# A change to a kernel

A Trainium2 kernel in Tile for eight cores. Each change is traced through the code before it is run; then its result is given, and at the end why.

## The inputs

From the reference program:

~~~python
kernel_name = 'mk_flamingo_gated_d2_seqx_r8_33f818'
~~~

The reference program's inputs, by name, type and shape, before any split over the cores:

~~~text
x: bfloat16 [64, 64, 128]
ctx_1024: bfloat16 [64, 64, 128]
g_xattn: bfloat16 [2]
g_ffn: bfloat16 [2]
L0_xattn_Wg: bfloat16 [128, 8]
L0_xattn_bg: bfloat16 [8]
L0_xattn_W1: bfloat16 [8, 128, 512]
L0_xattn_b1: bfloat16 [8, 512]
L0_xattn_W2: bfloat16 [8, 512, 128]
L0_xattn_b2: bfloat16 [8, 128]
L0_ffn_gate_w: bfloat16 [32, 128]
L0_ffn_gate_bias: bfloat16 [32]
L0_ffn_w_gate: bfloat16 [32, 64, 128]
L0_ffn_w_up: bfloat16 [32, 64, 128]
L0_ffn_w_down: bfloat16 [32, 128, 64]
L0_ffn_sh_gate: bfloat16 [128, 128]
L0_ffn_sh_up: bfloat16 [128, 128]
L0_ffn_sh_down: bfloat16 [128, 128]
L1_xattn_W_Q: bfloat16 [128, 128]
L1_xattn_b_Q: bfloat16 [128]
L1_xattn_W_K: bfloat16 [128, 128]
L1_xattn_b_K: bfloat16 [128]
L1_xattn_W_V: bfloat16 [128, 128]
L1_xattn_b_V: bfloat16 [128]
L1_xattn_W_O: bfloat16 [128, 128]
L1_xattn_b_O: bfloat16 [128]
L1_ffn_W1: bfloat16 [512, 128]
L1_ffn_b1: bfloat16 [512]
L1_ffn_W2: bfloat16 [128, 512]
L1_ffn_b2: bfloat16 [128]
~~~

## The kernel

This version passes the check below. Parts that the changes do not touch are left out, as marked.

~~~python
import contextlib
import concourse.bass as bass
import concourse.tile as tile
from concourse import mybir
from concourse.kernels.custom_comms.mesh import tile_mesh_allgather_device
BF = mybir.dt.bfloat16
HF = mybir.dt.float16
F32 = mybir.dt.float32
ALU = mybir.AluOpType
ACT = mybir.ActivationFunctionType
AX = mybir.AxisListType
GROUPS = [list(range(8))]
BIG = 3.0e38
NH = 2
TH = 2
HT = 256
LEAD = 6000.0
TICK, PHASE = 3413.0, 1850.0
PLA, PLB = "CCCCCCCC", "CCCCCCCC"
LEADG = 3000.0
LEAD3 = 0.0
LEAD4 = 0.0
NM = 5
NB = 4
class Bank:
    def __init__(self, vid, shadow, steps=()):
        self.vid, self.shadow, self.steps = vid, shadow, steps
    def _step(self, method, *args, **kw):
        return Bank(self.vid, getattr(self.shadow, method)(*args, **kw), self.steps + ((method, args, kw),))
    def __getitem__(self, key):
        return self._step("__getitem__", key)
    def __getattr__(self, name):
        if name in ("rearrange", "bitcast", "unsqueeze", "broadcast_to"):
            return lambda *args, **kw: self._step(name, *args, **kw)
        return getattr(self.shadow, name)
    def real(self, bank):
        for method, args, kw in self.steps:
            bank = getattr(bank, method)(*args, **kw)
        return bank
class Engine:
    def __init__(self, sched, name, eng):
        self.sched, self.name = sched, name
    def __getattr__(self, method):
        def call(*args, **kw):
            self.sched.add([(self.name, method)], args, kw)
        return call
class Schedule:
    LAT = {"PE": 200, "DVE": 130, "ACT": 140, "POOL": 90, "SP": 60}
    SELF = {"PE": 0, "DVE": 127, "ACT": 110, "POOL": 101, "SP": 0}
    TABLE = {"Silu": "silu", "Exp": "exp", "Gelu": "gelu"}
    def __init__(self, engines):
        self.engines = engines
        self.ops, self.hist, self.nv, self.kind, self.lead, self.parts = [], {}, 0, {}, 0.0, None
    def bank(self, shadow, kind):
        self.nv += 1
        self.kind[self.nv] = kind
        return Bank(self.nv, shadow)
# ... lines 58 to 61 left out
        row = 1
# ... lines 63 to 103 left out
    @contextlib.contextmanager
    def fuse(self):
        self.parts = []
        yield
        parts, self.parts = self.parts, None
        self.record(parts)
    def add(self, alts, args, kw):
        alts = [(x[0], x[1], x[2] if len(x) > 2 else kw) for x in alts]
        if self.parts is not None:
            self.parts.append((alts, args))
        else:
            self.record([(alts, args)])
    def record(self, parts):
# ... lines 117 to 119 left out
        for alts, args in parts:
# ... lines 121 to 148 left out
            else:
                for e, m, k in alts:
                    x = op["alts"].setdefault(e, [0, []])
                    x[0] = max(x[0], self.cost(e, m, k, w + r))
                    x[1].append((m, args, k))
            if eng == "PE":
                op["weight"] += kw["out"].free_size() * kw["lhsT" if "lhsT" in kw else "in_"].partition_size() / 128
            acc = method == "matmul" and not kw["start"]
            for ap, wr in [(a, False) for a in r] + [(a, True) for a in w]:
                b = self.box(ap)
                if method == "matmul" and wr and kw["start"]:
                    b = (b[0] // 32 * 32, -(-b[1] // 32) * 32, 0, 1 << 20)
                vid = getattr(ap, "vid", None)
                if vid:
                    op["vids"].add(vid)
                me.append((vid or ap.tensor.name, b, wr, acc and wr))
        pe = op["eng"] == "PE"
        for name, b, wr, ac in me:
            for j, b2, wr2, ac2 in self.hist.get(name, []):
                bank = name in self.kind and (self.ops[j]["eng"] == "PE") != pe
                if (wr or wr2) and not (ac and ac2) and b[0] < b2[1] and b2[0] < b[1] and (bank or (b[2] < b2[3] and b2[2] < b[3])):
                    op["pred"][j] = True
        for name, b, wr, ac in me:
            self.hist.setdefault(name, []).append((i, b, wr, ac))
        self.ops.append(op)
    def lat(self, a, ea, eb):
        if a["dma"]:
            return 900
        return self.SELF[ea] if ea == eb else self.LAT[ea]
    def run(self, banks, pools):
# ... lines 179 to 181 left out
        for op in ops:
            for j in op["pred"]:
                succ[j].append(op["i"])
            for v in op["vids"]:
                uses[v] = uses.get(v, 0) + 1
# ... lines 187 to 197 left out
        for op in ops:
            if not left[op["i"]]:
                for e in op["alts"]:
                    avail[e].append(op["i"])
        dma_free = hw_free = 0.0
        table = None
        order = []
        held, idle, place = {}, {b: 0.0 for b in range(len(banks))}, {}
        count = {}
        lane, nd = [0.0] * 8, 0
        def claim(i):
            need = [v for v in ops[i]["vids"] if v not in place]
            if not need:
                return 0.0, []
            allowed, keep = pools[self.kind[need[0]]]
            can = sorted((idle[b], b) for b in allowed if b in idle)
            if len(can) < len(need) + keep:
                return None
            return can[len(need) - 1][0], list(zip(need, [b for _, b in can]))
        while len(order) < len(ops):
            best = None
            for e, lst in avail.items():
                cand, short = [], []
                for i in lst:
                    cl = claim(i)
                    if cl is None:
                        short.append(i)
                        continue
                    t = max(free[e], ready[i], cl[0])
                    if ops[i]["table"] and ops[i]["table"] != table:
                        t += 1283
                    alts = ops[i]["alts"]
                    if len(alts) > 1:
                        mine = t + alts[e][0]
                        if any(max(free[x] + sum(ops[j]["alts"][x][0] for j in avail[x] if prio[j] > prio[i] and ready[j] <= t and (x == "DVE" or len(ops[j]["alts"]) == 1)),
                                   ready[i]) + alts[x][0] < mine for x in alts if x != e):
                            continue
                    cand.append((t, i, cl[1]))
                if short:
                    top = max(short, key=lambda i: prio[i])
# ... lines 238 to 245 left out
            op = ops[i]
            if op["table"]:
                table = op["table"]
            for x in op["alts"]:
                avail[x].remove(i)
# ... lines 251 to 258 left out
            free[e] = end = t + dur
            if op["dma"] and e == "POOL":
                free[e] = t + 510
                end = max(dma_free, t + 1500) + op["dma"] + 3000
# ... lines 263 to 274 left out
            for v in op["vids"]:
                uses[v] -= 1
                held[v] = max(held.get(v, 0.0), end + self.LAT[e])
                if not uses[v]:
                    idle[place[v]] = held[v]
            order.append(i)
            for k in succ[i]:
                left[k] -= 1
                if not left[k]:
                    for x in ops[k]["alts"]:
                        avail[x].append(k)
                    ready[k] = max((ops[j]["end"] + 0 for j in ops[k]["pred"] if "end" in ops[j]), default=0.0)
                ready[k] = max(ready[k], end + self.lat(op, e, ops[k]["eng"]))
            op["end"] = end
        real = lambda a: a.real(banks[place[a.vid]][:]) if isinstance(a, Bank) else a
# ... lines 290 to 294 left out
def input_shard_spec():
    ax = ("core_a", "core_b", "hbm")
    return {"x": (ax, None, None), "ctx_1024": (ax, None, None)}
def kernel(tc, ins, outs):
# ... lines 299 to 301 left out
    with contextlib.ExitStack() as st:
        cst = st.enter_context(tc.sbuf_pool(name="cst", bufs=1))
        pp = st.enter_context(tc.psum_pool(name="pp", bufs=1))
        banks = [pp.tile([128, 512], F32, name="ps%d" % i, tag="ps%d" % i) for i in range(8)]
        turn = {}
        sch = Schedule({"DVE": nc.vector, "ACT": nc.scalar, "POOL": nc.gpsimd, "PE": nc.tensor, "SP": nc.sync})
        V, S, G, PE, SP = [Engine(sch, n, e) for n, e in sch.engines.items()]
        def bank(kind, dt=F32):
            b = sch.bank(banks[0][:], kind)
            return b if dt == F32 else b.bitcast(dt)
        big = bigt = lambda dt=F32: bank("big", dt)
        sm = lambda dt=F32: bank("sm", dt)
        ya = lambda: bank("ya")
        def yacc():
            return ya()[:, 0:HT].rearrange("p (t d) -> p t d", d=128)
        def c(shape, dt, name):
            return cst.tile(shape, dt, name=name, tag=name)
        works = {}
        def w(shape, dt, name, bufs=2):
            k = turn.get(name, 0)
            turn[name] = k + 1
            key = "%s_%d" % (name, k % bufs)
            if key not in works:
                works[key] = c(shape, dt, key)
            return works[key]
        man = contextlib.ExitStack()
        man.enter_context(tc.manual_schedule(engines=None))
# ... lines 329 to 335 left out
        brow = c([1, 4, 128], BF, "brow")
        SP.dma_start(out=brow[0:1, 0, 0:8], in_=ins["L0_xattn_bg"].unsqueeze(0))
        w1 = c([128, 8, 512], BF, "w1")
        w1p = c([128, 8, 512], HF, "w1p")
        for g in range(4):
            SP.dma_start(out=w1[:, 2 * g:2 * g + 2, :], in_=ins["L0_xattn_W1"][2 * g:2 * g + 2].rearrange("e d f -> d e f"))
        G.dma_start(out=w1p[127:128, :, :], in_=ins["L0_xattn_b1"].unsqueeze(0))
        kx = c([128, NH * NB, 2, 2, 64], HF, "kx")
        vb = c([128, 64, 2, 9], HF, "vb")
        selc = c([128, 2, 2], F32, "selc")
        msc = c([128, 4], F32, "msc")
# ... lines 347 to 349 left out
        bqe = c([1, 2, 4, 2, 16], BF, "bqe")
        nmx = [c([128, 2, 4, 32], HF, "nmx%d" % h) for h in range(NH)]
        onesl = c([1, 512], BF, "onesl")
        onesrow = c([1, 128], BF, "onesrow")
        def make_identity_(t):
            V.memset(t[:], 0.0)
            G.affine_select(out=t[:], in_=t[:], compare_op=ALU.not_equal, fill=1.0, base=0, pattern=[[-1, 128]], channel_multiplier=1)
        dummy = c([128, 2], F32, "dummy")
        V.memset(dummy[:], 0.0)
        warm = c([128, 512], HF, "warm")
        V.memset(warm[:].bitcast(F32), 0.0)
        V.memset(onesrow[:], 1.0)
        V.memset(onesl[:], 1.0)
        V.memset(bke[:], 0.0)
        V.memset(bqe[:], 0.0)
        S.activation(out=dummy[:, 1:2], in_=dummy[:, 0:1], func=ACT.Silu)
        ident = c([128, 128], BF, "ident")
        make_identity_(ident)
        tm = c([128, 128], BF, "tm")
        G.affine_select(out=tm[:], in_=ident[:], compare_op=ALU.not_equal, fill=-1.0, base=-127, pattern=[[0, 128]], channel_multiplier=1)
        identh = c([128, 128], HF, "identh")
        make_identity_(identh)
        mhalf = c([128, TH], F32, "mhalf")
        V.memset(mhalf[:], -0.5)
# ... lines 374 to 397 left out
        for wT, n in ((wgT, "w_gate"), (wuT, "w_up")):
            flip(wT[:, 0:2048].unsqueeze(1), ins["L0_ffn_" + n].rearrange("e i d -> (e i) d"))
        for wT, m in ((wgT, "sh_gate"), (wuT, "sh_up")):
            flip(wT[:, 2048:2176].unsqueeze(1), ins["L0_ffn_" + m])
        flip(wdT[:, 16:17, :], ins["L0_ffn_sh_down"])
        f1r = c([128, 512], BF, "f1r")
        flip(f1r[:].unsqueeze(1), ins["L1_ffn_W1"])
        f2r = c([128, 512], BF, "f2r")
        flip(f2r[:].rearrange("p (c e) -> p c e", c=4), ins["L1_ffn_W2"])
        def wd_prep():
            for k in range(4):
                G.tensor_copy(out=wdc[:, 4 * k:4 * k + 4, :], in_=wdn[:].rearrange("p (q c) -> p c q", c=16)[:, 4 * k:4 * k + 4, :])
            flip(wdT[:, 0:16, :], wdc[:].rearrange("p c q -> p (c q)"))
        wd_prep()
        def small_loads():
            G.dma_start(out=g_s[:, 0:2], in_=ins["g_xattn"].partition_broadcast(128))
            G.dma_start(out=gw_s[0:32, :], in_=ins["L0_ffn_gate_w"])
            G.dma_start(out=g_s[:, 2:4], in_=ins["g_ffn"].partition_broadcast(128))
            G.dma_start(out=gb_s[:], in_=ins["L0_ffn_gate_bias"].partition_broadcast(128))
            G.dma_start(out=gw_s[32:36, :], in_=ins["L1_ffn_b1"].rearrange("(c p) -> c p", p=128))
            for be, n in ((bke, "b_K"), (bqe, "b_Q")):
                for e in range(2):
                    G.dma_start(out=be[0:1, e, :, 0, :], in_=ins["L1_xattn_" + n].rearrange("(g e c) -> e g c", g=4, e=2)[e].unsqueeze(0))
            for i, n in ((3, "xattn_b_V"), (1, "xattn_b_O"), (2, "ffn_b2")):
                G.dma_start(out=brow[0:1, i, :], in_=ins["L1_" + n].unsqueeze(0))
        small_loads()
        ev_dve = lambda o, i: V.tensor_copy(out=o, in_=i)
        ev_act = lambda o, i: S.copy(out=o, in_=i)
        ev_any = lambda o, i: sch.add([("DVE", "tensor_copy"), ("ACT", "copy")], (), dict(out=o, in_=i))
        ev_q = lambda o, i, b: sch.add([("DVE", "tensor_scalar", dict(out=o, in0=i, scalar1=b, scalar2=None, op0=ALU.add)),
                                        ("ACT", "activation", dict(out=o, in_=i, func=ACT.Identity, bias=b))], (), None)
        ev_k = lambda o, i, m, b: sch.add([("ACT", "activation", dict(out=o, in_=i, func=ACT.Identity, scale=m, bias=b)),
                                           ("DVE", "tensor_scalar", dict(out=o, in0=i, scalar1=m, scalar2=b, op0=ALU.mult, op1=ALU.add))], (), None)
        mult = lambda **kw: sch.add([("DVE", "tensor_tensor"), ("POOL", "tensor_tensor")], (), dict(op=ALU.mult, **kw))
        NT = NH * TH
        wps = ya()
        def keep_warm(n):
            for _ in range(n):
                PE.matmul(out=wps[:], lhsT=warm[:, 0:128], rhs=warm[:], start=True, stop=True)
# ... lines 437 to 440 left out
        lnk = [0]
        def ln_stats(src, pieces=False):
            stt = stp[lnk[0] % 4]
            lnk[0] += 1
            mv = w([128, TH, 2], F32, "bnmv", 3)
            rs = w([128, TH], F32, "bnrs", 3)
            for t in range(TH):
                V.bn_stats(out=stt[:, t, 0:6], in_=src[:, t, :])
            for t in range(TH):
                V.bn_aggr(out=mv[:, t, :], in_=stt[:, t, :])
            G.tensor_tensor(out=rs[:], in0=mv[:, :, 1], in1=mhalf[:], op=ALU.pow)
            return mv, rs
        def ln_norm(src, st_, one=False):
            mv, rs = st_
            xh = w([128, TH, 128], HF, "xh")
            for t in range(TH):
                V.tensor_scalar(out=xh[:, t, :], in0=src[:, t, :], scalar1=mv[:, t, 0:1], scalar2=rs[:, t:t + 1],
                                                                                    op0=ALU.subtract, op1=ALU.mult)
            if one:
                V.memset(xh[:, :, 127:128], 1.0)
            return xh
        def tpose(srcs, get=None):
            dt = srcs[0].dtype
            idt = ident if dt == BF else identh
            p = (get or sm)(dt)
            pv = p[:].rearrange("p (n m) -> p n m", m=128)
            k, m = srcs[0].shape
            for i, s_ in enumerate(srcs):
                PE.transpose(out=pv[0:m, i, 0:k], in_=s_, identity=idt[0:k, 0:k])
            return pv[0:m, 0:len(srcs), 0:k]
        def ln_T(xh, get=None):
            return tpose([xh[:, t, :] for t in range(TH)], get)
        def ln_ev(ps, nm, ev):
            xT = w([128, TH, 128], HF, "xT" + nm)
            ev(xT[:], ps)
            return xT[:].rearrange("p t m -> p (t m)")
# ... lines 477 to 480 left out
        for t in range(NT):
            PE.matmul(out=lgv[:, t, :], lhsT=ctxT[:, 0, HT * (t // TH) + t % TH:HT * (t // TH + 1):2], rhs=wg_s[:], start=True, stop=False)
            PE.matmul(out=lgv[:, t, :], lhsT=onesrow[:], rhs=brow[0:1, 0, 0:8], start=False, stop=True)
        xh1 = [None, None]
        xh1[0] = ln_norm(x_s[:, 0, :, :], st1[0], True)
        def fold(e):
            p = big()
            PE.matmul(out=p[:], lhsT=tm[:], rhs=w1[:, e, :], start=True, stop=True)
            ev_any(w1p[0:127, e, :], p[0:127, :])
        lg = c([128, NT, 8], F32, "lg")
        V.tensor_copy(out=lg[:], in_=lgv)
# ... lines 492 to 494 left out
        V.tensor_copy(out=m8b[:, :, 0:2], in_=m8[:, :, 0:2])
        sm2 = c([128, NT], F32, "sm2")
        V.tensor_tensor(out=sm2[:], in0=m8[:, :, 0], in1=m8[:, :, 1], op=ALU.add)
        ex = c([128, NT, 8], F32, "ex")
        V.scalar_tensor_tensor(out=ex[:], in0=sm2[:].unsqueeze(2).broadcast_to([128, NT, 8]), scalar=-0.5, in1=lg[:], op0=ALU.mult, op1=ALU.add)
        S.activation(out=ex[:], in_=ex[:], func=ACT.Tanh)
        lgr = c([128, NT, 8], F32, "lgr")
        for t in range(NT):
            V.match_replace(out=lgr[:, t, :], in_to_replace=m8b[:, t, :], in_values=lg[:, t, :], imm_value=-BIG)
        msk = c([128, NT, 8], F32, "msk")
        V.tensor_tensor(out=msk[:], in0=lg[:], in1=lgr[:], op=ALU.not_equal)
        V.scalar_tensor_tensor(out=msk[:], in0=ex[:], scalar=1.0, in1=msk[:], op0=ALU.add, op1=ALU.mult)
        xT1 = [None, None]
        p = ln_T(xh1[0])
        xT1[0] = ln_ev(p, "1", ev_dve)
        c1r = c([128, NT, 8, 16], HF, "c1r")
        V.tensor_scalar(out=c1r[:], in0=msk[:].unsqueeze(3).broadcast_to([128, NT, 8, 16]), scalar1=0.5, scalar2=None, op0=ALU.mult)
        cb1 = c([128, NT, 128], HF, "cb1")
        p = tpose([c1r[:, t, :, :].rearrange("p e r -> p (e r)") for t in range(NT)])
        ev_any(cb1[:], p)
        for e in range(8):
            fold(e)
        xh1[1] = ln_norm(x_s[:, 1, :, :], st1[1], True)
        p = ln_T(xh1[1])
        xT1[1] = ln_ev(p, "1", ev_any)
        keep_warm(1)
        tg = c([128, 4], F32, "tg")
        G.memset(wke[:], 0.0)
        G.memset(wqe[:], 0.0)
        for h in range(NH):
            G.memset(nmx[h][:], 0.0)
        sv_ = selc[:].rearrange("p e h -> p (e h)")
        G.tensor_tensor(out=sv_, in0=ident[:, 16:20], in1=ident[:, 52:56], op=ALU.add)
        G.tensor_tensor(out=sv_, in0=sv_, in1=ident[:, 88:92], op=ALU.add)
        G.tensor_tensor(out=sv_, in0=sv_, in1=ident[:, 124:128], op=ALU.add)
        G.memset(vb[:], 0.0)
        for hh in range(2):
            G.memset(vb[64 * hh:64 * hh + 64, :, hh, 8:9], 1.0)
        w1f = w1p[:].rearrange("p e f -> p (e f)")
        def table(func, after, lead=1e6):
            sch.lead = lead
            S.activation(out=dummy[:, 1:2], in_=after, func=func)
            sch.lead = 0.0
        every = [c([128, 8, TH * 128], BF, "every%d" % h) for h in range(NH)]
        x1 = c([128, NH, TH, 128], F32, "x1")
        def moe1(h, plan):
            yv = yacc()
            cb = cb1[:, h * TH:(h + 1) * TH, :].rearrange("p t m -> p (t m)").unsqueeze(1).broadcast_to([128, 2, HT])
            pend = []
            def second():
                q, hs = pend.pop(0)
                for f in range(2):
                    for t in range(TH):
                        PE.matmul(out=yv[:, t, :], lhsT=hs[:, f, t * 128:(t + 1) * 128], rhs=w2[:, 2 * q + f, :], start=False,
                                  stop=(q == 15 and f == 1), skip_group_check=True)
            fin = []
            def finish():
                a, b = fin.pop(0)
                mult(out=a[:], in0=b[:], in1=cb)
            for q in range(16):
                hp = big()
                hv = hp[:].rearrange("p (f t) -> p f t", f=2)
                for f in range(2):
                    PE.matmul(out=hv[:, f, :], lhsT=w1f[:, 2 * q + f::32], rhs=xT1[h], start=True, stop=True)
                if q == 1:
                    for t in range(TH):
                        PE.matmul(out=yv[:, t, :], lhsT=cb1[:, h * TH + t, :], rhs=b2r[:], start=(t == 0), stop=False, skip_group_check=True)
                hs = w([128, 2, HT], HF, "hs", 16)
                old = len(fin)
                if plan[q] == "D":
                    V.scalar_tensor_tensor(out=hs[:], in0=hv, scalar=0.0, in1=cb, op0=ALU.max, op1=ALU.mult)
                else:
                    hr = w([128, 2, HT], HF, "hr", 12)
                    S.activation(out=hr[:], in_=hv, func=ACT.Relu)
                    if True:
                        fin.append((hs, hr))
                yield
                if old:
                    finish()
                pend.append((q, hs))
                if len(pend) > 4:
                    second()
# ... lines 577 to 583 left out
            for t in range(TH):
                if h == 1 and t == 1:
                    for k in range(NH):
                        G.tensor_copy(out=every[k][:, 0, 0:2], in_=x1[:, 1, 0, 0:2])
                V.scalar_tensor_tensor(out=x1[:, h, t, :], in0=yv[:, t, :], scalar=tg[:, 0:1], in1=x_s[:, h, t, :], op0=ALU.mult, op1=ALU.add)
        x2 = c([128, NH, TH, 128], F32, "x2")
        gwT = c([128, 36], BF, "gwT")
        def prep2():
            ev_act(gwT[:].unsqueeze(1), tpose([gw_s[:]], bigt))
            yield
        gbh = c([128, 32], F32, "gbh")
        V.tensor_scalar(out=gbh[:], in0=gb_s[:], scalar1=0.5, scalar2=None, op0=ALU.add)
        def gate2(h, out):
# ... lines 597 to 610 left out
            for t in range(TH):
                PE.matmul(out=lv[:, t, :], lhsT=xT[:, t * 128:(t + 1) * 128], rhs=gwT[:, 0:32], start=True, stop=True)
            out.append(xT)
            yield
            sc = w([128, TH, 32], F32, "sc")
            S.activation(out=sc[:], in_=lv, func=ACT.Tanh, scale=0.5)
            yield
            sb = w([128, TH, 32], F32, "sb")
            V.scalar_tensor_tensor(out=sb[:], in0=sc[:], scalar=0.5, in1=gbh[:].unsqueeze(1).broadcast_to([128, TH, 32]), op0=ALU.mult, op1=ALU.add)
            V.tensor_scalar(out=sc[:], in0=sc[:], scalar1=0.5, scalar2=0.5, op0=ALU.mult, op1=ALU.add)
            yield
            sv = sb[:].rearrange("p t (g a b) -> p (t g) a b", a=2, b=2)
            NG = TH * 8
# ... lines 624 to 651 left out
            V.tensor_tensor(out=mk[:].rearrange("p t (g a) -> p (t g) a", a=4), in0=sb[:].rearrange("p t (g a) -> p (t g) a", a=4),
                            in1=gr[:].rearrange("p t g -> p (t g)").unsqueeze(2).broadcast_to([128, NG, 4]), op=ALU.mult)
            yield
            e8 = w([128, TH, 8], F32, "e8")
# ... lines 656 to 663 left out
            yield
            V.tensor_tensor(out=er[:], in0=er[:], in1=sc[:], op=ALU.mult)
            yield
            s2 = w([128, TH], F32, "s2")
            V.tensor_reduce(out=s2[:], in_=er[:], axis=AX.X, op=ALU.add)
            yield
            V.tensor_scalar(out=s2[:], in0=s2[:], scalar1=1e-20, scalar2=0.4, op0=ALU.add, op1=ALU.mult)
            yield
            V.reciprocal(out=s2[:], in_=s2[:])
            yield
            c2r = w([128, TH, 32, 4], HF, "c2r")
            V.tensor_tensor(out=c2r[:], in0=er[:].unsqueeze(3).broadcast_to([128, TH, 32, 4]), in1=s2[:].unsqueeze(2).unsqueeze(3).broadcast_to([128, TH, 32, 4]), op=ALU.mult)
            yield
            p = tpose([c2r[:, t, :, :].rearrange("p e r -> p (e r)") for t in range(TH)])
            yield
            yield
            cb2 = w([128, TH, 128], HF, "cb2")
            ev_dve(cb2[:], p)
            out.append(cb2[:].rearrange("p t m -> p (t m)").unsqueeze(1).broadcast_to([128, 2, HT]))
        def moe2(h, xT, cb2, plan, last=None):
            yv = yacc()
# ... lines 685 to 687 left out
            def second():
                oi, c0, n, aw = pend.pop(0)
                for k in range(n):
                    for t in range(TH):
                        PE.matmul(out=yv[:, t, :], lhsT=aw[:, k, t * 128:(t + 1) * 128], rhs=wdT[:, c0 + k, :],
                                  start=(oi == 0 and k == 0 and t == 0), stop=(oi == 8), skip_group_check=True)
            def finish():
                a, b, d = fin.pop(0)
                (V.tensor_tensor(out=a[:], in0=b, in1=d[:], op=ALU.mult) if isinstance(b, Bank) else mult(out=a[:], in0=b, in1=d[:]))
            for oi, (c0, c1_) in enumerate(order):
                n = c1_ - c0
                guv = [bank("m%d" % h)[:].rearrange("p (k t) -> p k t", k=2) for _ in range(2)]
                for i, wT in enumerate((wgT, wuT)):
                    for k in range(n):
                        PE.matmul(out=guv[i][:, k, :], lhsT=(wT[:, c0 + k:2048:16] if c0 < 16 else wT[:, 2048:2176]), rhs=xT, start=True, stop=True)
                sg = w([128, 2, HT], HF, "sg", 11)
                S.activation(out=sg[:, 0:n, :], in_=guv[0][:, 0:n, :], func=ACT.Silu)
                if oi == 8 and last is not None:
                    last(sg)
                aw = w([128, 2, HT], HF, "aw", 11)
                if c0 == 16:
                    yield
                    V.tensor_tensor(out=aw[:, 0:n, :], in0=guv[1][:, 0:n, :], in1=sg[:, 0:n, :], op=ALU.mult)
                    yield
                else:
                    av = w([128, 2, HT], HF, "av", 11)
                    how = plan[oi - 1]
                    if how == "C":
                        uh = w([128, 2, HT], HF, "uh", 11)
                        S.copy(out=uh[:], in_=guv[1])
                    yield
                    if len(fin) > 1:
                        finish()
                        yield
                    mult(out=av[:], in0=(uh if how == "C" else sg)[:], in1=cb2)
                    fin.append((aw, guv[1], av) if how == "M" else (aw, av[:], sg))
                    yield
                pend.append((oi, c0, n, aw))
                if len(pend) > 3:
                    second()
# ... lines 728 to 734 left out
            for t in range(TH):
                V.scalar_tensor_tensor(out=x2[:, h, t, :], in0=yv[:, t, :], scalar=tg[:, 2:3], in1=x1[:, h, t, :], op0=ALU.mult, op1=ALU.add)
        cdup = c([128, 8, 2, 64], BF, "cdup")
        G.tensor_copy(out=cdup[:], in_=ctxT[:].rearrange("p a (b k) -> p b a k", k=64).broadcast_to([128, 8, 2, 64]))
        def prep3a():
            for wt, i in ((wke, 0), (wqe, 2)):
                G.tensor_copy(out=wt[:, :, :, 0, :], in_=wqkvo[:, i, :].rearrange("p (g e c) -> p e g c", g=4, e=2))
            V.tensor_reduce(out=msc[:], in_=ident[:].rearrange("p (g x d) -> p x g d", x=4, d=8), axis=AX.XY, op=ALU.add)
        bcol = c([128, 4], F32, "bcol")
        kb = c([128, 2, 2], F32, "kb")
        bvb = c([128, 128], BF, "bvb")
        obb = c([128, 2, 128], F32, "obb")
        def prep3b():
            bp = big()
            for i, be in enumerate((bke, bqe)):
                for e in range(2):
                    PE.matmul(out=bp[:, 2 * i + e:2 * i + e + 1], lhsT=be[0:1, e].rearrange("p g z c -> p (g z c)"), rhs=onesl[:, 0:1],
                              start=(i + e == 0), stop=True, skip_group_check=True)
            V.tensor_copy(out=bcol[:], in_=bp[:, 0:4])
            for e in range(2):
                V.scalar_tensor_tensor(out=kb[:, e, :], in0=msc[:, 0:2], scalar=bcol[:, e:e + 1], in1=selc[:, e, :], op0=ALU.mult, op1=ALU.add)
            bp = big()
            PE.matmul(out=bp[:, 0:128], lhsT=brow[0:1, 3, :], rhs=onesrow[:], start=True, stop=True)
            ev_any(bvb[:], bp[:, 0:128])
            bp = big()
            PE.matmul(out=bp[:, 0:128], lhsT=bvb[:], rhs=wqkvo[:, 3, :], start=True, stop=False, skip_group_check=True)
            PE.matmul(out=bp[:, 0:128], lhsT=onesrow[:], rhs=brow[0:1, 1, :], start=False, stop=True, skip_group_check=True)
            PE.matmul(out=bp[:, 128:256], lhsT=onesrow[:], rhs=brow[0:1, 2, :], start=False, stop=True, skip_group_check=True)
            for i in range(2):
                S.activation(out=obb[:, i, :], in_=bp[:, 128 * i:128 * i + 128], func=ACT.Copy, scale=tg[:, 2 * i + 1:2 * i + 2])
        def prep3():
            prep3a()
            prep3b()
            yield
            for e in range(2):
                kp = big()
                PE.matmul(out=kp[:], lhsT=wke[:, e].rearrange("p g z c -> p (g z c)"), rhs=ctxT[:, 0, :], start=True, stop=True)
                yield
                yield
                for i in range(2):
                    ev_k(kx[:, :, e, i, :], kp[:].rearrange("p (b k) -> p b k", k=64), msc[:, i:i + 1], kb[:, e, i:i + 1])
                    yield
                    yield
            for b4 in range(2):
                vp = big()
                for b in range(4):
                    bb = b4 * 4 + b
                    PE.matmul(out=vp[:, b * 128:(b + 1) * 128], lhsT=cdup[:, bb].rearrange("p a k -> p (a k)"), rhs=wqkvo[:, 1, :],
                              start=(b == 0), stop=(b == 3), skip_group_check=True)
                vv = vp[:].rearrange("p (bj h d) -> p bj h d", bj=32, h=2)
                yield
                for hh in range(2):
                    S.copy(out=vb[64 * hh:64 * hh + 64, b4 * 32:(b4 + 1) * 32, hh, 0:8], in_=vv[64 * hh:64 * hh + 64, :, hh, :])
                yield
        x3 = c([128, NH, TH, 128], F32, "x3")
        x2b = c([128, NH, TH, 128], F32, "x2b")
        x3b = c([128, NH, TH, 128], F32, "x3b")
        def attn_q(h, out):
            xv = x2[:, h, :, :]
            G.tensor_tensor(out=x2b[:, h], in0=xv, in1=obb[:, 0:1].broadcast_to([128, TH, 128]), op=ALU.add)
            qps = ya()
            qpv = qps[:].rearrange("p (e m) -> p e m", e=2)
            st_ = ln_stats(xv)
            yield
            yield
            xh = ln_norm(xv, st_)
            yield
            p = ln_T(xh)
            yield
            xT = ln_ev(p, "3", ev_dve)
            yield
            xb = xT.rearrange("p (t b j) -> p b t j", t=TH, b=NB)
            for e in range(2):
                PE.matmul(out=qpv[:, e, :], lhsT=wqe[:, e].rearrange("p g z c -> p (g z c)"), rhs=xb, start=(e == 0), stop=False, skip_group_check=True)
            yield
            q0 = w([128, 2, NB, 64], HF, "q0")
            for e in range(2):
                ev_q(q0[:, e].rearrange("p b q -> p (b q)"), qpv[:, e], bcol[:, 2 + e:3 + e])
            yield
            nm = w([128, 2, 4, 4], HF, "nm")
            for g0 in (0, 2):
                sps = [big() for g in range(2)]
                for e in range(2):
                    for a in range(2):
                        with sch.fuse():
                            for b in (2 * a, 2 * a + 1):
                                for g in (g0, g0 + 1):
                                    PE.matmul(out=sps[g - g0][64 * (b % 2):64 * (b % 2) + 64, (2 * a + e) * 128:(2 * a + e + 1) * 128],
                                              lhsT=q0[32 * g:32 * g + 32, e, b, :], rhs=kx[32 * g:32 * g + 32, h * NB + b, e].rearrange("p i k -> p (i k)"),
                                              start=True, stop=True, skip_group_check=True, tile_position=(32 * g, 64 * (b % 2)))
                yield
                for g in (g0, g0 + 1):
                    V.tensor_reduce(out=nm[:, :, g, :], in_=sps[g - g0][:].rearrange("p (a x k) -> p a x k", a=2, k=64), axis=AX.X, op=ALU.max, negate=True)
                    yield
            for g in ():
                V.tensor_reduce(out=nm[:, :, g, :], in_=sps[g][:].rearrange("p (a x k) -> p a x k", a=2, k=64), axis=AX.X, op=ALU.max, negate=True)
                yield
            V.tensor_copy(out=nmx[h][:, :, :, 16:32], in_=nm[:].rearrange("p a g x -> p a (g x)").unsqueeze(2).broadcast_to([128, 2, 4, 16]))
            yield
            for e in range(2):
                for bp in range(2):
                    PE.matmul(out=qpv[:, e, bp * 128:(bp + 1) * 128], lhsT=nmx[h][:, bp].rearrange("p g x -> p (g x)"), rhs=identh[:],
                              start=False, stop=True, skip_group_check=True)
            yield
            qx = w([128, 2, NB, 64], HF, "qx")
            for e in range(2):
                ev_q(qx[:, e].rearrange("p b q -> p (b q)"), qpv[:, e], bcol[:, 2 + e:3 + e])
            out.append(qx)
            yield
        def attn_s(h, qx):
            cT = w([128, TH, NB, 32], HF, "cT")
            cs = big()
            for g0 in (0, 2):
                sps = [big() for g in range(2)]
                for b in range(NB):
                    for e in range(2):
                        with sch.fuse():
                            for g in (g0, g0 + 1):
                                PE.matmul(out=sps[g - g0][:].rearrange("p (a e b q) -> p a e b q", a=2, e=2, b=2)[:, b // 2, e, b % 2, :],
                                          lhsT=kx[32 * g:32 * g + 32, h * NB + b, e].rearrange("p i k -> p (i k)"),
                                          rhs=qx[32 * g:32 * g + 32, e, b, :], start=True, stop=True, skip_group_check=True, tile_position=(32 * g, 0))
                yield
                for g in (g0, g0 + 1):
                    pT = w([128, 2, 2, 2, 64], HF, "pT", 8)
                    S.activation(out=pT[:].rearrange("p a e b q -> p (a e b q)"), in_=sps[g - g0][:], func=ACT.Exp, scale=float(8.0 ** -0.5))
                    if h == 1 and g == 3:
                        table(ACT.Gelu, pT[:, 0, 0, 0, 0:1])
                    for a in range(2):
                        for e in range(2):
                            with sch.fuse():
                                for b in range(2):
                                    k = 2 * g + e
                                    PE.matmul(out=cs[64 * b:64 * b + 64, 144 * a + 18 * k:144 * a + 18 * k + 18], lhsT=pT[:, a, e, b, :],
                                              rhs=vb[:, (h * NB + 2 * a + b) * 8 + k].rearrange("p h d -> p (h d)"), start=(k == 0 and a == 0), stop=True,
                                              skip_group_check=True, tile_position=(0, 64 * b))
                yield
            yield
            cv = cs[:, 0:288].rearrange("p (n d) -> p n d", d=9)
            rc = w([128, 32], F32, "rc", 2)
            cr = w([128, 32, 8], HF, "cr", 2)
            V.reciprocal(out=rc[:], in_=cv[:, :, 8])
            V.tensor_tensor(out=cr[:], in0=cv[:, :, 0:8], in1=rc[:].unsqueeze(2).broadcast_to([128, 32, 8]), op=ALU.mult)
            crv = cr[:].rearrange("p (a n) d -> p a (n d)", a=2)
            p = tpose([crv[:, a] for a in range(2)])
            for a in range(2):
                ev_any(cT[:, :, 2 * a:2 * a + 2, :].rearrange("p t b j -> p b t j"), p[:, a, :].rearrange("p (b t j) -> p b t j", b=2, t=TH))
            yield
            ov = sm()
            o2 = ov[:, 0:HT].rearrange("p (t d) -> p t d", t=TH)
            for t in range(TH):
                PE.matmul(out=o2[:, t, :], lhsT=cT[:, t].rearrange("p b j -> p (b j)"), rhs=wqkvo[:, 3, :], start=(t == 0), stop=True, skip_group_check=True)
            yield
            for t in range(TH):
                V.scalar_tensor_tensor(out=x3[:, h, t, :], in0=o2[:, t, :], scalar=tg[:, 1:2], in1=x2b[:, h, t, :], op0=ALU.mult, op1=ALU.add)
            yield
        f1T = c([128, 512], BF, "f1T")
        f2T = c([128, 512], BF, "f2T")
        def prep4():
            ones_f = c([128, 128], F32, "ones_f")
            G.memset(ones_f[:], 1.0 / 65536.0)
            asum = c([128, 2], F32, "asum")
            for i, src in enumerate((f1r, f2r)):
                ab = w([128, 512], BF, "ab")
                S.activation(out=ab[:], in_=src[:], func=ACT.Abs, accum_out=asum[:, i:i + 1])
                yield
            scp = big()
            PE.matmul(out=scp[:, 0:2], lhsT=ones_f[:], rhs=asum[:], start=True, stop=True)
            yield
            thr = c([128, 4], F32, "thr")
            V.tensor_scalar(out=thr[:, 0:2], in0=scp[:, 0:2], scalar1=1e-8, scalar2=0.5, op0=ALU.max, op1=ALU.mult)
            V.tensor_scalar(out=thr[:, 2:4], in0=scp[:, 0:2], scalar1=1e-8, scalar2=-0.5, op0=ALU.max, op1=ALU.mult)
            yield
            for i, (src, ft) in enumerate(((f1r, f1T), (f2r, f2T))):
                neg = w([128, 512], BF, "neg")
                for o, k, op in ((neg, 2 + i, ALU.is_lt), (ft, i, ALU.is_gt)):
                    G.tensor_scalar(out=o[:], in0=src[:], scalar1=thr[:, k:k + 1], scalar2=None, op0=op)
                G.tensor_tensor(out=ft[:], in0=ft[:], in1=neg[:], op=ALU.subtract)
                yield
        mine = [c([128, TH, 128], BF, "mine%d" % h) for h in range(NH)]
        of = out.rearrange("b s d -> (b s) d").rearrange("(r h p t) d -> h r p t d", r=8, h=NH, t=TH)
        def ffn(h):
            xv = x3[:, h, :, :]
            G.tensor_tensor(out=x3b[:, h], in0=xv, in1=obb[:, 1:2].broadcast_to([128, TH, 128]), op=ALU.add)
            st_ = ln_stats(xv)
            yield
            yield
            xh = ln_norm(xv, st_)
            yield
            p = ln_T(xh)
            yield
            xT = ln_ev(p, "4", ev_dve)
            yield
            gh = w([128, 4, HT], HF, "gh")
            for f in range(4):
                hp = big()
                PE.matmul(out=hp[:, 0:HT], lhsT=f1T[:, f * 128:(f + 1) * 128], rhs=xT, start=True, stop=True)
                S.activation(out=gh[:, f, :], in_=hp[:, 0:HT], func=ACT.Gelu, bias=gwT[:, 32 + f:33 + f])
            ov = yacc()
            for f in range(4):
                for t in range(TH):
                    PE.matmul(out=ov[:, t, :], lhsT=gh[:, f, t * 128:(t + 1) * 128], rhs=f2T[:, f * 128:(f + 1) * 128], start=(f == 0 and t == 0), stop=(f == 3), skip_group_check=True)
            yield
            V.scalar_tensor_tensor(out=mine[h][:], in0=ov, scalar=tg[:, 3:4], in1=x3b[:, h, :, :], op0=ALU.mult, op1=ALU.add)
        def send(h):
            tile_mesh_allgather_device(tc, every[h][:], mine[h][:].rearrange("p t d -> p (t d)"), "R p f -> S p R f", replica_groups=GROUPS)
            for r in range(0, 8, 4):
                (nc.sync if r else nc.scalar).dma_start(out=of[h, r:r + 4].rearrange("r p t d -> p r (t d)"), in_=every[h][:, r:r + 4, :])
        def ahead(g, lead):
            while True:
                sch.lead = lead
                r = next(g, "end")
                sch.lead = 0.0
                if r == "end":
                    return
                yield
        def step(g, n=1):
            for _ in range(n):
                if next(g, "end") == "end":
                    return False
            return True
        def chain(*gs):
            for g in gs:
                yield from g
        def run(*gs):
            for g in gs:
                while step(g):
                    pass
        def weave(main, *sides):
            q = 0
            due = [0.0] * len(sides)
            while step(main):
                for i, (g, q0_, n) in enumerate(sides):
                    if q >= q0_:
                        due[i] += n
                        while due[i] >= 1:
                            step(g)
                            due[i] -= 1
                q += 1
        def late(n, f):
            for _ in range(n):
                yield
            f()
        def early():
            S.activation(out=tg[:], in_=g_s[:], func=ACT.Tanh)
        ax = chain(prep2(), ahead(prep4(), LEAD4), ahead(prep3(), LEAD3))
        weave(ahead(moe1(0, "DAPDAPADPADAPADA"), LEAD), (late(6, early), 0, 1), (ax, 5, 0.5))
        ga, gb = [], []
        g0 = ahead(gate2(0, ga), LEAD + LEADG)
        weave(moe1(1, "DAPDAPADPADAPADA"), (g0, 0, 1), (ax, 0, 0.7))
        run(g0, ax)
        g1 = ahead(gate2(1, gb), LEADG)
        weave(ahead(moe2(0, *ga, plan=PLA), LEAD), (g1, 0, 1.5))
        run(g1)
        qa, qb = [], []
        a0 = ahead(attn_q(0, qa), LEAD)
        weave(moe2(1, *gb, plan=PLB, last=lambda sg: table(ACT.Exp, sg[:, 0, 0:1])), (a0, 0, 0.6))
        run(a0)
        a1 = attn_q(1, qb)
# ... lines 993 to 1000 left out
        short = (0, 1, 2, 3, 4, 5)
        sch.run(banks, {"big": (short, 1), "m0": (short, 1), "m1": (short[:NM], 0), "sm": (short, 0), "ya": ((6, 7), 0)})
        man.close()
        send(0)
        send(1)
~~~

## The check

Each version is built for the chip and then run in the instruction-level simulator with its race detector on. The run must end, and the outputs must be finite and agree with the reference within bounds. A version can fail by a data race, a semaphore race, a deadlock, NaN or inf, wrong values, a read of memory that it has not written, or a refusal by the build. The simulator fills memory that was never written with NaN and refuses most reads of bytes that still belong to an earlier tile. Tile gives a tile its slot at its first write; tiles of one tag take their slots in the order in which the code first writes them, while other ready work may be reordered; a deadlock over slots is found when the kernel is built.

## Change 1, to the kernel above

~~~diff
--- before.py
+++ after.py
@@ -811,74 +811,70 @@
             for e in range(2):
                 ev_q(q0[:, e].rearrange("p b q -> p (b q)"), qpv[:, e], bcol[:, 2 + e:3 + e])
             yield
-            nm = w([128, 2, 4, 4], HF, "nm")
-            for g0 in (0, 2):
-                sps = [big() for g in range(2)]
-                for e in range(2):
-                    for a in range(2):
+            qx = w([128, 2, NB, 64], HF, "qx")
+            out.append(qx)
+            for a in range(2):
+                nm = w([128, 4, 4], HF, "nm", 4)
+                sps = [big() for k in range(2)]
+                for g2 in range(2):
+                    for e in range(2):
                         with sch.fuse():
                             for b in (2 * a, 2 * a + 1):
-                                for g in (g0, g0 + 1):
-                                    PE.matmul(out=sps[g - g0][64 * (b % 2):64 * (b % 2) + 64, (2 * a + e) * 128:(2 * a + e + 1) * 128],
+                                for k in range(2):
+                                    g = 2 * k + g2
+                                    PE.matmul(out=sps[k][64 * (b % 2):64 * (b % 2) + 64, (2 * g2 + e) * 128:(2 * g2 + e + 1) * 128],
                                               lhsT=q0[32 * g:32 * g + 32, e, b, :], rhs=kx[32 * g:32 * g + 32, h * NB + b, e].rearrange("p i k -> p (i k)"),
                                               start=True, stop=True, skip_group_check=True, tile_position=(32 * g, 64 * (b % 2)))
                 yield
-                for g in (g0, g0 + 1):
-                    V.tensor_reduce(out=nm[:, :, g, :], in_=sps[g - g0][:].rearrange("p (a x k) -> p a x k", a=2, k=64), axis=AX.X, op=ALU.max, negate=True)
+                for k in range(2):
+                    V.tensor_reduce(out=nm[:, 2 * k:2 * k + 2, :], in_=sps[k][:].rearrange("p (a x k) -> p a x k", a=2, k=64), axis=AX.X, op=ALU.max, negate=True)
                     yield
-            for g in ():
-                V.tensor_reduce(out=nm[:, :, g, :], in_=sps[g][:].rearrange("p (a x k) -> p a x k", a=2, k=64), axis=AX.X, op=ALU.max, negate=True)
-                yield
-            V.tensor_copy(out=nmx[h][:, :, :, 16:32], in_=nm[:].rearrange("p a g x -> p a (g x)").unsqueeze(2).broadcast_to([128, 2, 4, 16]))
-            yield
-            for e in range(2):
-                for bp in range(2):
-                    PE.matmul(out=qpv[:, e, bp * 128:(bp + 1) * 128], lhsT=nmx[h][:, bp].rearrange("p g x -> p (g x)"), rhs=identh[:],
+                V.tensor_copy(out=nmx[h][:, a, :, 16:32], in_=nm[:].rearrange("p g x -> p (g x)").unsqueeze(1).broadcast_to([128, 4, 16]))
+                yield
+                for e in range(2):
+                    PE.matmul(out=qpv[:, e, a * 128:(a + 1) * 128], lhsT=nmx[h][:, a].rearrange("p g x -> p (g x)"), rhs=identh[:],
                               start=False, stop=True, skip_group_check=True)
-            yield
-            qx = w([128, 2, NB, 64], HF, "qx")
-            for e in range(2):
-                ev_q(qx[:, e].rearrange("p b q -> p (b q)"), qpv[:, e], bcol[:, 2 + e:3 + e])
-            out.append(qx)
-            yield
+                yield
+                for e in range(2):
+                    ev_q(qx[:, e, 2 * a:2 * a + 2].rearrange("p b q -> p (b q)"), qpv[:, e, a * 128:(a + 1) * 128], bcol[:, 2 + e:3 + e])
+                yield
         def attn_s(h, qx):
             cT = w([128, TH, NB, 32], HF, "cT")
-            cs = big()
-            for g0 in (0, 2):
-                sps = [big() for g in range(2)]
-                for b in range(NB):
-                    for e in range(2):
-                        with sch.fuse():
-                            for g in (g0, g0 + 1):
-                                PE.matmul(out=sps[g - g0][:].rearrange("p (a e b q) -> p a e b q", a=2, e=2, b=2)[:, b // 2, e, b % 2, :],
-                                          lhsT=kx[32 * g:32 * g + 32, h * NB + b, e].rearrange("p i k -> p (i k)"),
-                                          rhs=qx[32 * g:32 * g + 32, e, b, :], start=True, stop=True, skip_group_check=True, tile_position=(32 * g, 0))
-                yield
-                for g in (g0, g0 + 1):
-                    pT = w([128, 2, 2, 2, 64], HF, "pT", 8)
-                    S.activation(out=pT[:].rearrange("p a e b q -> p (a e b q)"), in_=sps[g - g0][:], func=ACT.Exp, scale=float(8.0 ** -0.5))
-                    if h == 1 and g == 3:
-                        table(ACT.Gelu, pT[:, 0, 0, 0, 0:1])
-                    for a in range(2):
+            for a in range(2):
+                sps = [big() for k in range(2)]
+                for g2 in range(2):
+                    for b in range(2):
                         for e in range(2):
                             with sch.fuse():
+                                for k in range(2):
+                                    g = 2 * k + g2
+                                    PE.matmul(out=sps[k][:].rearrange("p (g e b q) -> p g e b q", g=2, e=2, b=2)[:, g2, e, b, :],
+                                              lhsT=kx[32 * g:32 * g + 32, h * NB + 2 * a + b, e].rearrange("p i k -> p (i k)"),
+                                              rhs=qx[32 * g:32 * g + 32, e, 2 * a + b, :], start=True, stop=True, skip_group_check=True, tile_position=(32 * g, 0))
+                yield
+                cs = big()
+                for k in range(2):
+                    pT = w([128, 2, 2, 2, 64], HF, "pT", 8)
+                    S.activation(out=pT[:].rearrange("p g e b q -> p (g e b q)"), in_=sps[k][:], func=ACT.Exp, scale=float(8.0 ** -0.5))
+                    if h == 1 and a == 1 and k == 1:
+                        table(ACT.Gelu, pT[:, 0, 0, 0, 0:1])
+                    for g2 in range(2):
+                        for e in range(2):
+                            n = 4 * k + 2 * g2 + e
+                            with sch.fuse():
                                 for b in range(2):
-                                    k = 2 * g + e
-                                    PE.matmul(out=cs[64 * b:64 * b + 64, 144 * a + 18 * k:144 * a + 18 * k + 18], lhsT=pT[:, a, e, b, :],
-                                              rhs=vb[:, (h * NB + 2 * a + b) * 8 + k].rearrange("p h d -> p (h d)"), start=(k == 0 and a == 0), stop=True,
+                                    PE.matmul(out=cs[64 * b:64 * b + 64, 18 * n:18 * n + 18], lhsT=pT[:, g2, e, b, :],
+                                              rhs=vb[:, (h * NB + 2 * a + b) * 8 + n].rearrange("p h d -> p (h d)"), start=(n == 0), stop=True,
                                               skip_group_check=True, tile_position=(0, 64 * b))
                 yield
-            yield
-            cv = cs[:, 0:288].rearrange("p (n d) -> p n d", d=9)
-            rc = w([128, 32], F32, "rc", 2)
-            cr = w([128, 32, 8], HF, "cr", 2)
-            V.reciprocal(out=rc[:], in_=cv[:, :, 8])
-            V.tensor_tensor(out=cr[:], in0=cv[:, :, 0:8], in1=rc[:].unsqueeze(2).broadcast_to([128, 32, 8]), op=ALU.mult)
-            crv = cr[:].rearrange("p (a n) d -> p a (n d)", a=2)
-            p = tpose([crv[:, a] for a in range(2)])
-            for a in range(2):
-                ev_any(cT[:, :, 2 * a:2 * a + 2, :].rearrange("p t b j -> p b t j"), p[:, a, :].rearrange("p (b t j) -> p b t j", b=2, t=TH))
-            yield
+                cv = cs[:, 0:144].rearrange("p (n d) -> p n d", d=9)
+                rc = w([128, 16], F32, "rc", 4)
+                cr = w([128, 16, 8], HF, "cr", 4)
+                V.reciprocal(out=rc[:], in_=cv[:, :, 8])
+                V.tensor_tensor(out=cr[:], in0=cv[:, :, 0:8], in1=rc[:].unsqueeze(2).broadcast_to([128, 16, 8]), op=ALU.mult)
+                p = tpose([cr[:].rearrange("p n d -> p (n d)")])
+                ev_any(cT[:, :, 2 * a:2 * a + 2, :].rearrange("p t b j -> p b t j"), p[:, 0, :].rearrange("p (b t j) -> p b t j", b=2, t=TH))
+                yield
             ov = sm()
             o2 = ov[:, 0:HT].rearrange("p (t d) -> p t d", t=TH)
             for t in range(TH):
~~~

### Trace

1. Hunks in diff order.
 - attn_q: `qx` is allocated and appended to `out` before the score loop. The outer loop becomes `a` (block pair). `nm` shrinks to [128, 4, 4] with 4 buffers.
 - Score matmuls: bank `sps[k]`, with `g = 2 * k + g2`, columns `(2 * g2 + e) * 128`.
 - Reduce writes `nm[:, 2k:2k+2, :]`; the copy into `nmx[h][:, a, :, 16:32]`, the mask matmuls into `qpv` and `ev_q` become per `a`.
 - attn_s: outer loop `a`, score banks `sps[k]` again hold `g = 2k + g2`. `cs` is one bank per `a` with 144 columns, and `rc`, `cr`, the transpose and the `cT` write are per `a`.

2. Reduce and mask indices. For k=1, `sps[1]` holds g=2 at columns 0..255 and g=3 at 256..511. The view "p (a x k)" with a=2, k=64 gives axes (g2, x=(e,i), key), and the output `nm[:, 2:4, :]` is [128, 2, 4], so g2=0 goes to row 2 and g2=1 to row 3. This matches `g = 2 * k + g2`. The copy flattens (g x) to 16 and broadcasts over 4, and the destination `nmx[h][:, a, :, 16:32]` is [128, 4, 16]. Shapes agree, and the lower 16 of each 32 were zeroed by `G.memset(nmx[h][:], 0.0)`.

3. Accumulation into `qpv`. Do the a=1 mask matmuls still add onto the Q projection after a=0 was read? The projection opened the bank with `start=(e == 0)`, and its writes set the bits of all 512 columns. The mask matmuls use `start=False`, and the `ev_q` reads do not change the bits. Columns 128..255 of each e still accumulate. The `ev_q` read of a=0 and the PE write of a=1 share a bank. In `record`, `bank = name in self.kind and (...) != pe` makes any PE/non-PE pair with a write an ordered pair, and Tile serializes two engines on one bank. No fault here.

4. attn_s value indices. `n = 4 * k + 2 * g2 + e` equals 2g+e: k=0,g2=0,e=0 gives 0; k=1,g2=0,e=1 gives 5; k=1,g2=1,e=1 gives 7. The `vb` index `(h * NB + 2 * a + b) * 8 + n` is the old one. Columns run 18n..18n+17, ending at 143, and `cv` reads 0..143 as 16 groups of 9. `start=(n == 0)` opens both halves (b=0 on partitions 0..63, b=1 on 64..127), and the others find clear bits and overwrite. These use all 128 rows, so they have one row position, 0. The `cT` slice `2a:2a+2` covers both pairs by the end, before the `wqkvo` matmul reads it.

5. Bank counts. attn_s has two `sps` plus `cs` from "big", as before, now released per `a`. attn_q has two at a time, as before. Nothing grows.

6. Early `out.append(qx)`. Could attn_s be recorded ahead of the `ev_q` writes? Head 0 has `run(a0)` first; the attn_s calls lie in left-out lines 993 to 1000. No finding rests on that.

7. Row tiles per bank, attn_q. What shares `sps[0]`? In the removed code, `sps[g - g0]` took a single g for its whole use, so every matmul in one bank came from row tile 32*g. In the new code, `tile_position=(32 * g, 64 * (b % 2))` with `g = 2 * k + g2` gives, for a=0:
 - g2=0, e=0: (0,0)→`sps[0]`, (64,0)→`sps[1]`, (0,64)→`sps[0]`, (64,64)→`sps[1]`.
 - g2=0, e=1: the same four positions, columns 128..255.
 - g2=1, e=0: (32,0)→`sps[0]` partitions 0..63, columns 256..383; (96,0)→`sps[1]`; then (32,64) and (96,64).
 - g2=1, e=1: the same, columns 384..511.
 So bank `sps[0]` is written from row tile 0 and then row tile 32, and bank `sps[1]` from row tiles 64 and 96. Partitions 0..63 are common to (0,0) and (32,0), so the quadrants match as well.

8. Is there something that orders the (0,·) writes before the (32,·) writes? They differ in columns, but `start` widens the box to `0, 1 << 20`, so `record` gives the g2=1 op a predecessor. That predecessor fixes only the issue order in this scheduler: `SELF["PE"]` is 0, both ops are on PE, and no other engine's instruction sits between them. Tile gives two TensorE instructions queue order only, and that does not suffice across row tiles. The Trainium skill's TensorE page states that matmuls in different row groups run concurrently with starts about 4 ns apart. These stream 128 columns, about 53 ns warm. Between the last (0,0) into `sps[0]` and the first (32,0) lie only three matmuls, (64,0), (0,64) and (64,64), themselves on other tiles. The (0,64) write is nearer still to the (32,64) one by the same spacing. The earlier write can therefore still be streaming when the later starts.

9. Consequence of that overlap. The Trainium skill's PSUM page says that two TensorE writes from different row tiles of one tiling mode into one bank and quadrant raise `PSUM_COLLISION` at four or more fp32 columns per matmul, and that software must keep them apart. Each of these writes has 128 columns. No semaphore or reader stands between g2=0 and g2=1: the `yield` and the reduce come after both.

10. Same question in attn_s. `tile_position=(32 * g, 0)` with `g = 2 * k + g2`: g2=0 issues rows 0 and 64 for b and e, four fused pairs; then g2=1 issues rows 32 and 96 into the same two banks, on all 128 partitions. The last row-0 write to `sps[0]` is followed by one row-64 matmul and then by the row-32 write to `sps[0]`. The same conflict arises, with even less distance.

11. Other new operands. `rc` [128, 16] and `cr` [128, 16, 8] have four buffers; the VectorE instructions reading `cv` take one PSUM tensor each; the `tpose` source is [128, 128] HF with `identh`. Legal.

12. Weighing. Layouts, accumulation bits and bank counts hold. Parts of `record` and `run` are left out, but the printed lines supply no completion wait between two PE ops. The fault is that two row tiles now share one PSUM bank with only queue order between them, in every attn_q and attn_s trip. It is met first in attn_q(0), at the g2=0 to g2=1 transition in `sps[0]`. Values would probably be right in a serial model, so the expected report is the PSUM bank conflict from the race detector.

Verdict before the run: it fails with a data race (chance of passing: 9 in 100).

### Result

The version failed with a data race.

~~~text
concourse.bass_interp.WorkerRaceCondition: Worker process crashed during simulation: 1 (exit code 1), 2 (exit code 1), 3 (exit code 1), 4 (exit code 1), 5 (exit code 1), 6 (exit code 1), 7 (exit code 1), 8 (exit code 1)
Worker 1 raised bass_rust.PsumBankConflict: PSUM bank conflict (core 0): PE WRITE(ps1_101) and the earlier PE WRITE(ps1_101) both use PSUM bank 1, partitions 0-31, and nothing orders them: the earlier instruction is PE instruction #733 and engine PE is only synchronized with PE instructions through #715. PSUM collision: two Tensor Engine matmuls from different row tiles (stationary operands at SBUF partitions 0 and 32, tiling mode 32x64) write the same PSUM bank quadrant (partitions 0-63 and 0-63) without ordering. The PE array runs different row tiles of one tiling mode concurrently; on trn2  [cut]
Prior Instruction I-1055 :  PE Matmult out=[dt.float32@ps1_101_set+128:[[512, 64], [1, 128]]] in=[dt.float16@kx_116_set+128:[[2048, 32], [1, 128]], dt.float16@q0_0_303_set+256:[[512, 32], [1, 64]]] start_tensor_calc=True stop_tensor_calc=True tile_size=(32, 64) tile_position=(0, 0) ldweights=False  layer=timed_kernel
Current Instruction I-1060 :  PE Matmult out=[dt.float32@ps1_101_set+256:[[512, 64], [1, 128]]] in=[dt.float16@kx_116_set+65536:[[2048, 32], [1, 128]], dt.float16@q0_0_303_set+16384:[[512, 32], [1, 64]]] start_tensor_calc=True stop_tensor_calc=True tile_size=(32, 64) tile_position=(32, 0) ldweights=False  layer=timed_kernel
Prior Instruction Traceback:
File "kernel.py", line 998, in kernel
sch.run(banks, {"big": (short, 1), "m0": (short, 1), "m1": (short[:NM], 0), "sm": (short, 0), "ya": ((6, 7), 0)})
File "kernel.py", line 293, in run
getattr(self.engines[e], method)(*map(real, args), **{k: real(v) for k, v in kw.items()})
~~~

## Trying a fix

Steps 7 to 9 found this fault. #733, tile_position (32, 0), writes ps1_101 from column 256 after I-1055 at (0, 0), from column 128; PE is synchronized only through #715. Step 10 names the same slip in attn_s. Each bank needs one g; pairing by a can stay.

~~~diff
--- before.py
+++ after.py
@@ -816,6 +816,6 @@
             for a in range(2):
                 nm = w([128, 4, 4], HF, "nm", 4)
-                sps = [big() for k in range(2)]
                 for g2 in range(2):
+                    sps = [big() for k in range(2)]
                     for e in range(2):
                         with sch.fuse():
@@ -823,11 +823,11 @@
                                 for k in range(2):
                                     g = 2 * k + g2
-                                    PE.matmul(out=sps[k][64 * (b % 2):64 * (b % 2) + 64, (2 * g2 + e) * 128:(2 * g2 + e + 1) * 128],
+                                    PE.matmul(out=sps[k][64 * (b % 2):64 * (b % 2) + 64, e * 128:(e + 1) * 128],
                                               lhsT=q0[32 * g:32 * g + 32, e, b, :], rhs=kx[32 * g:32 * g + 32, h * NB + b, e].rearrange("p i k -> p (i k)"),
                                               start=True, stop=True, skip_group_check=True, tile_position=(32 * g, 64 * (b % 2)))
-                yield
-                for k in range(2):
-                    V.tensor_reduce(out=nm[:, 2 * k:2 * k + 2, :], in_=sps[k][:].rearrange("p (a x k) -> p a x k", a=2, k=64), axis=AX.X, op=ALU.max, negate=True)
                     yield
+                    for k in range(2):
+                        V.tensor_reduce(out=nm[:, 2 * k + g2, :], in_=sps[k][:, 0:256].rearrange("p (x k) -> p x k", k=64), axis=AX.X, op=ALU.max, negate=True)
+                        yield
                 V.tensor_copy(out=nmx[h][:, a, :, 16:32], in_=nm[:].rearrange("p g x -> p (g x)").unsqueeze(1).broadcast_to([128, 4, 16]))
                 yield
@@ -842,6 +842,8 @@
             cT = w([128, TH, NB, 32], HF, "cT")
             for a in range(2):
-                sps = [big() for k in range(2)]
+                cs = big()
+                pT = [w([128, 2, 2, 2, 64], HF, "pT", 8) for k in range(2)]
                 for g2 in range(2):
+                    sps = [big() for k in range(2)]
                     for b in range(2):
                         for e in range(2):
@@ -849,20 +851,17 @@
                                 for k in range(2):
                                     g = 2 * k + g2
-                                    PE.matmul(out=sps[k][:].rearrange("p (g e b q) -> p g e b q", g=2, e=2, b=2)[:, g2, e, b, :],
+                                    PE.matmul(out=sps[k][:, 0:256].rearrange("p (e b q) -> p e b q", e=2, b=2)[:, e, b, :],
                                               lhsT=kx[32 * g:32 * g + 32, h * NB + 2 * a + b, e].rearrange("p i k -> p (i k)"),
                                               rhs=qx[32 * g:32 * g + 32, e, 2 * a + b, :], start=True, stop=True, skip_group_check=True, tile_position=(32 * g, 0))
-                yield
-                cs = big()
-                for k in range(2):
-                    pT = w([128, 2, 2, 2, 64], HF, "pT", 8)
-                    S.activation(out=pT[:].rearrange("p g e b q -> p (g e b q)"), in_=sps[k][:], func=ACT.Exp, scale=float(8.0 ** -0.5))
-                    if h == 1 and a == 1 and k == 1:
-                        table(ACT.Gelu, pT[:, 0, 0, 0, 0:1])
-                    for g2 in range(2):
+                    yield
+                    for k in range(2):
+                        S.activation(out=pT[k][:, g2].rearrange("p e b q -> p (e b q)"), in_=sps[k][:, 0:256], func=ACT.Exp, scale=float(8.0 ** -0.5))
+                        if h == 1 and a == 1 and g2 == 1 and k == 1:
+                            table(ACT.Gelu, pT[k][:, g2, 0, 0, 0:1])
                         for e in range(2):
                             n = 4 * k + 2 * g2 + e
                             with sch.fuse():
                                 for b in range(2):
-                                    PE.matmul(out=cs[64 * b:64 * b + 64, 18 * n:18 * n + 18], lhsT=pT[:, g2, e, b, :],
+                                    PE.matmul(out=cs[64 * b:64 * b + 64, 18 * n:18 * n + 18], lhsT=pT[k][:, g2, e, b, :],
                                               rhs=vb[:, (h * NB + 2 * a + b) * 8 + n].rearrange("p h d -> p (h d)"), start=(n == 0), stop=True,
                                               skip_group_check=True, tile_position=(0, 64 * b))
~~~

Each score bank now holds one row tile in 256 written columns, and a reader on VectorE or ScalarE separates its reuses. Values keep their indices; n == 0 still opens cs first, and pT still uses eight buffers. A score group claims two banks; cs spans both groups, as before the change. The new risk is bank exhaustion or an ordering fault in left-out scheduler lines, which seems small. Chance of passing: 84 in 100.

The patched version passed the check.

The patch has four hunks, two in `attn_q` and two in `attn_s`. They pass together; neither function's part was tested alone, nor was the patch run on a chip. The patch cures the fault. It keeps the pairing by `a` but gives up whole-bank reads: eight reduces and eight Exps of 256 columns per head, where the failing version had four of 512. The cause misreads one number: "#733, tile_position (32, 0)". The message gives #733 to "the earlier instruction", I-1055 at (0, 0); I-1060 is at (32, 0).

## Why change 1 failed

The deciding rule is in the message and in the Trainium skill's PSUM page: different row tiles may not write one bank quadrant concurrently, and software must order them. In the starting kernel `sps[g - g0]` held a single g, so each bank had one row tile and was read before its reuse. A chip would be harmed as well: the PSUM page gives error 1004 as measured for such pairs. This kernel itself was not run on a chip.

The trace in hindsight. The forecast before the first run was right. Step 7 decided it by listing the row tiles per bank, and step 8 showed that only queue order stands between them. False in step 8: "nearer still to the (32,64) one". Between (0,64) and (32,64) lie (64,64), (32,0) and (96,0), three matmuls, the same as between (0,0) and (32,0). Step 10's attn_s conflict was not reported in the failing run, which stopped earlier. It follows from the same rule, and the patched version does not have it. Step 6 left its doubt to lines not printed; the patched version keeps the early `out.append(qx)` and passed. Step 8 leans on `record`, which is partly left out. The failing run settles step 12's doubt over a missing completion wait: the message says nothing orders the pair.

To carry over. When a change regroups row-tiled matmuls (`tile_position=(32 * g, ...)`) over PSUM banks, list the row tiles of one tiling mode that write each bank quadrant and look for a completion wait or an explicit drain between different ones, since disjoint columns and queue order do not protect them.
